# A change to a kernel

A Trainium2 kernel in raw Bass. Each change is traced through the code before it is run; then its result is given, and at the end why.

## The inputs

From the reference program:

~~~python
kernel_name = 'mk_decoder_preln_d1_seqx_r8_9d40ed'
~~~

The reference program's inputs, by name, type and shape:

~~~text
x: float32 [4, 512, 128]
ctx_1024: float32 [4, 77, 128]
L0_attn_w_norm_in: float32 [128]
L0_attn_conv_w: float32 [128, 4]
L0_attn_conv_b: float32 [128]
L0_attn_wq: float32 [128, 512]
L0_attn_wk: float32 [128, 512]
L0_attn_wv: float32 [128, 1024]
L0_attn_w_out: float32 [1024, 128]
L0_attn_w_spike: float32 [128, 512]
L0_attn_w_au: float32 [128, 64]
L0_attn_b_au: float32 [64]
L0_attn_w_ad: float32 [64, 512]
L0_attn_b_ad: float32 [512]
L0_attn_alpha_spike: float32 [1, 8, 64]
L0_attn_w_beta: float32 [128, 8]
L0_attn_b_beta: float32 [8]
L0_attn_beta_spike: float32 [1, 8, 64]
L0_attn_w_hn: float32 [8, 128]
L0_attn_w_u1: float32 [128, 64]
L0_attn_b_u1: float32 [64]
L0_attn_w_u2: float32 [64, 128]
L0_attn_b_u2: float32 [128]
L0_attn_w_ffn: float32 [128]
L0_attn_w_ff1: float32 [128, 512]
L0_attn_w_ff3: float32 [128, 512]
L0_attn_w_ff2: float32 [512, 128]
L0_xattn_Wq: float32 [128, 1024]
L0_xattn_bq: float32 [1024]
L0_xattn_Wk: float32 [128, 1024]
L0_xattn_bk: float32 [1024]
L0_xattn_Wv: float32 [128, 1024]
L0_xattn_bv: float32 [1024]
L0_xattn_Wo: float32 [1024, 128]
L0_xattn_bo: float32 [128]
L0_xattn_ln_gamma: float32 [128]
L0_xattn_ln_beta: float32 [128]
L0_ffn_k0: bool [256, 512]
L0_ffn_k1: bool [512, 512]
L0_ffn_k2: bool [512, 128]
L0_ffn_s0: float32 []
L0_ffn_s1: float32 []
L0_ffn_s2: float32 []
~~~

## The kernel

This version passes the check below. Parts that the changes do not touch are left out, as marked.

~~~python
from contextlib import ExitStack
import concourse.bass as bass
from concourse import mybir
P = 128
F32 = mybir.dt.float32
U32 = mybir.dt.uint32
U8 = mybir.dt.uint8
ACT = mybir.ActivationFunctionType
ALU = mybir.AluOpType
AX = mybir.AxisListType
VEC = {}
_at = 0
# ... lines 13 to 19 left out
def decoder_kernel(nc, x, ctx_in, vec_in, wq, wk, w_spike, wv, w_out, w_au, w_ad, w_beta, w_u1, w_u2,
                   w_ff1, w_ff3, w_ff2, Wq, Wk, Wv, Wo, k0, k1, k2, out):
    B, T, D = x.shape
    TOK = B * T
    NT = TOK // P
    DK, DV = 64, 128
# ... lines 26 to 28 left out
    LEVELS = 6
    R = w_au.shape[1]
    FT = w_ff1.shape[1] // P
    XP = Wq.shape[1] // P
    XH = 2 * XP
    S = ctx_in.shape[1]
    CTX = B * S
    assert D == P and 2 * DK == P and DV == P and T == 512 and HP == 4 and XP == 8
    ctx = ExitStack()
    with ctx:
        def sb(name, shape, dt=F32):
            return ctx.enter_context(nc.sbuf_tensor(name, shape, dt))
        def sem(name):
            return ctx.enter_context(nc.semaphore(name))
        banks = ctx.enter_context(nc.psum_tensor("banks", [P, 8 * 512], F32))
        bank = [banks[:, 512 * i:512 * i + 512] for i in range(8)]
# ... lines 45 to 61 left out
        def region(shape, of=work, cursor=used):
            n = 1
            for s in shape:
                n *= s
            flat = of[:, cursor[0]:cursor[0] + n]
            cursor[0] += n
            assert cursor[0] <= of.shape[1], cursor
            names = "abcd"[:len(shape)]
            if len(shape) == 1:
                return flat
            sizes = {c: s for c, s in zip(names[1:], shape[1:])}
            return flat.rearrange(f"p ({' '.join(names)}) -> p {' '.join(names)}", **sizes)
# ... lines 74 to 77 left out
        wbeta_rep = region([HP, 2, DK])
# ... lines 79 to 85 left out
        ROWS = P // GROUPS
# ... lines 87 to 105 left out
        rr, bh, bz, r2 = [region([NT]) for _ in range(4)]
# ... lines 107 to 115 left out
        assert NROW * DK == LEVELS * P
# ... lines 117 to 127 left out
        def by_batch(ps):
            return ps.rearrange("p (b t) -> p b t", b=B)
# ... lines 130 to 166 left out
        group_rows = [slice(ROWS * g, ROWS * g + ROWS) for g in range(GROUPS)]
        used[0] = 0
        wout_sb = region([2 * HP, D])
        ctx_sb = region([B, D])[0:S]
        rows_start = used[0]
        assert rows_start <= HP * P + HP * 2 * DK + HP * P
# ... lines 173 to 179 left out
        EA = spare_region([3, LEVELS + 1, HP, C])
# ... lines 181 to 190 left out
        tot_two = [[None] + [region([HP, C >> l]) for l in range(1, LEVELS)] for _ in range(2)]
# ... lines 192 to 253 left out
        head_rows = [slice(C * par, C * par + C) for par in range(2)]
# ... lines 255 to 258 left out
        def packed(ps, l):
            return ps[:, 0:HP * W].rearrange("p (a j t) -> p a j t", a=HP, t=1 << l)
# ... lines 261 to 263 left out
        crossed = [(par, 2 * ((par + swap) % 2) + s) for s in range(2) for swap in range(2) for par in range(2)]
        def from_head(par, hp):
            return head_rows[par], hp
        def to_time(par, hp):
            return head_rows[hp // 2], 2 * par + hp % 2
        class Round:
            def __init__(self, it):
                c = it // B
                self.it, self.b = it, it % B
                self.tok = slice(self.b * T + c * C, self.b * T + c * C + C)
                self.c = c
                self.two, self.three, self.four = it % 2, it % 3, it % 4
                self.chunk = slice(self.b * C, self.b * C + C)
# ... lines 277 to 295 left out
        with nc.Block() as block:
            @block.sync
            def _(sp):
# ... lines 299 to 314 left out
            def _(gp):
# ... lines 316 to 337 left out
                def scales(first, n, done):
                    cols = slice(first * B, (first + n) * B)
# ... lines 340 to 372 left out
                for par in range(2):
                    gp.tensor_copy(pick[:, ROWS + par:ROWS + par + 1], bdones[:, C * par:C * par + 1]).then_inc(pick_ok, 1)
# ... lines 375 to 380 left out
                for slot in range(3):
                    gp.tensor_copy(EA[:, slot, 0], eye.unsqueeze(1).broadcast_to([P, HP, C])).then_inc(zeroed, 1)
# ... lines 383 to 426 left out
            def _(ve):
# ... lines 428 to 468 left out
                def prefix(n, l):
                    ve.wait_ge(lvl_mm, n.it * LEVELS + l + 1)
                    ve.wait_ge(kq_ok, n.it * NKQ + l + 1)
                    if l == 0:
                        second = KQ[:, n.four].rearrange("p x a (j s) -> p x a j s", s=2)[:, :, :, :, 1]
                        by = aT[:, :, n.tok].rearrange("p a (j s) -> p a j s", s=2)[:, :, :, 0].unsqueeze(1)\
                            .broadcast_to([P, 2, HP, W])
                    else:
                        second = KQ[:, n.four].rearrange("p x a (j s t) -> p x a j s t", s=2, t=1 << l)[:, :, :, :, 1]
                        by = tot_two[n.two][l].rearrange("p a (j s) -> p a j s", s=2)[:, :, :, 0:1].unsqueeze(1)\
                            .broadcast_to([P, 2, HP, W >> l, 1 << l])
                        ve.wait_ge(tot_ok, n.it * NTOT + l)
                    ve.tensor_tensor(second, second, by, ALU.mult).then_inc(kq_ok, 1)
                def suffix(n, l):
# ... lines 483 to 487 left out
                    else:
                        by = tot_two[n.two][l].rearrange("p a (j s) -> p a j s", s=2)[:, :, :, 1:2]\
                            .broadcast_to([P, HP, W >> l, 1 << l])
                        ve.wait_ge(ks_ok, n.it * NKS + l)
                    ve.tensor_tensor(first, first, by, ALU.mult).then_inc(ks_ok, 1)
                def diagonal(n):
# ... lines 494 to 496 left out
                    ve.tensor_tensor(EA[:, n.three, LEVELS], diag_out, eye.unsqueeze(1).broadcast_to([P, HP, C]), ALU.mult)\
                        .then_inc(aq_ok, 1)
                    ve.wait_ge(aq_ok, n.it + 1)
                def keep(n, l):
                    late = late_mask[:, l].rearrange("p (j t) -> p j t", t=1 << l).bitcast(U32).unsqueeze(1).unsqueeze(1)\
                        .broadcast_to([P, 2, HP, W >> l, 1 << l])
                    pair = EA[:, n.three].rearrange("p e a t -> p e (a t)")[:, l:LEVELS + 1:LEVELS - l]
                    kept = pair.rearrange("p x (a j s t) -> p x a j s t", a=HP, s=2, t=1 << l)[:, :, :, :, 1]
# ... lines 505 to 515 left out
                def update(n, half):
                    ve.wait_ge(s_dec, n.it + 1)
                    ve.wait_ge(s_mm, n.it + 1)
                    heads = slice(2 * half, 2 * half + 2)
                    ve.tensor_tensor(state[:, n.b, heads, :], state[:, n.b, heads, :], value_out[:, heads], ALU.add)\
# ... lines 521 to 606 left out
                ve.tensor_copy(wbeta_rep, wbeta_sb.rearrange("p (a b) -> p a b", b=2).unsqueeze(3)
                               .broadcast_to([P, HP, 2, DK])).then_inc(gate_w, 1)
# ... lines 609 to 673 left out
            def _(pe):
# ... lines 675 to 724 left out
                def sum_squares(k, h):
# ... lines 726 to 731 left out
                    at = ROWS - norm_row(k, h)
                    for g, rows in enumerate(group_rows):
                        last = pe.matmul(bank[SS_BANK][rows, :], pick[:, at:at + ROWS], sq_buf[:, GROUPS * h + g, :],
                                         start=k <= 1 and h == 0, stop=k in (0, NPAIR - 1) and h == 1, skip_group_check=True)
                    last.then_inc(ss_mm, 1)
                def spread_norm(k, h):
# ... lines 738 to 746 left out
                    at = DK * norm_row(k, h)
                    for g, rows in enumerate(group_rows):
                        last = pe.matmul(bank[spread_bank(k, g)][:, :], spread[rows, at:at + 2 * DK],
# ... lines 750 to 825 left out
                def values(n):
                    pe.wait_ge(s_ok, n.it * 2)
                    pe.wait_ge(ksn_ok, min(n.it + 2, ROUNDS))
                    for par in range(2):
                        for half, to in enumerate(head_rows):
                            pe.matmul(value_out[to, 2 * par:2 * par + 2], hT[:, n.tok],
                                      wv_sb[:, 2 * half:2 * half + 2, par, :], start=True, stop=False,
# ... lines 833 to 848 left out
                def read_state(n, swap):
# ... lines 850 to 854 left out
                    for s in range(2):
                        for par in range(2):
                            hp = 2 * ((par + swap) % 2) + s
                            (rows, hp), (to, a) = from_head(par, hp), to_time(par, hp)
# ... lines 859 to 996 left out
            def _(ac):
                def square_rows(k):
                    ac.wait_ge(mean_ok, k + 1)
                    for b in range(B):
                        col = slice(k * B + b, k * B + b + 1)
                        last = ac.activation(hn(k)[:, b], of_pair(xn, k)[:, b], ACT.Square, bias=neg_mean[:, col],
                                             accum_out=square_sum[:, col])
# ... lines 1004 to 1009 left out
                def stairs():
                    ac.wait_ge(folded, NFOLD)
                    for g, rows in enumerate(group_rows):
                        last = ac.copy(spread[rows].rearrange("p (r d) -> p r d", d=DK),
                                       ident[rows, ROWS * g:ROWS * g + NROW].unsqueeze(2).broadcast_to([ROWS, NROW, DK]))
                    last.then_inc(spread_ok, 1)
                def normal(k):
                    ac.wait_ge(std_ok, 2 if k == 0 else 4)
                    for b in range(B):
                        col = slice(k * B + b, k * B + b + 1)
                        last = ac.activation(hn(k)[:, b], of_pair(xn, k)[:, b], ACT.Identity, bias=bh[:, col], scale=rr[:, col])
                    last.then_inc(hn_ok, 1)
                def centred(k):
                    ac.wait_ge(std_ok, 2 if k == 0 else 4)
                    for b in range(B):
                        col = slice(k * B + b, k * B + b + 1)
                        last = ac.activation(zn(k)[:, b], of_pair(xn, k)[:, b], ACT.Identity, bias=bz[:, col],
                                             scale=inv_std[:, col])
# ... lines 1028 to 1119 left out
                def keep_out(n):
                    ac.wait_ge(yout_mm, n.it + 1)
                    for par, dst in enumerate((qT, kT)):
                        ac.copy(dst[:, :, n.tok].rearrange("p (x s) t -> p s x t", s=2),
                                turned[:, 2 * par:2 * par + 2].rearrange("p s (x t) -> p s x t", x=2))\
# ... lines 1125 to 1179 left out
                soft_conv(2)
                keep_qk(4, 2)
                keep_h0(3)
                soft_conv(3)
                soft_au(2)
                keep_qk(6, 2)
                soft_au(3)
                norm_root(0)
                centred(0)
                centred(1)
                keep_z(0)
                centred(2)
                keep_z(1)
                centred(3)
                keep_z(2)
                keep_z(3)
                keep_qk(8, 4)
                soft_alpha(first[0])
                keep_qk(12, 1)
                soft_beta(first[0])
                keep_qk(13, 2)
                soft_alpha(first[1])
                keep_qk(15, 1)
                soft_beta(first[1])
                keep_qk(16, 2)
                soft_alpha(first[2])
                keep_qk(18, 2)
                soft_beta(first[2])
                keep_qk(20, 3)
                soft_alpha(first[3])
                keep_qk(23, 9)
                norm_root(1)
                for n in range(HP, NSD):
                    keep_drive(n)
                rounds(body)
        late = gates[:, :, :, :].rearrange("p g a t -> p (g a t)")
        late_at, used[0] = [0], rows_start
        def late_region(shape):
            return region(shape, late, late_at)
        wff1_sb = late_region([FT * P])
        wff3_sb = late_region([FT * P])
        wff2_sb = late_region([FT, D])
        Wq_sb = late_region([XP, P])
        Wk_sb = late_region([XP, P])
        Wv_sb = late_region([XP * P])
        Wo_sb = late_region([XP, D])
        N0 = k0.shape[1]
        F2 = N0 // P
        w0_sb = late_region([2, N0])
        w1_sb = late_region([F2, k1.shape[1]])
        w2_sb = late_region([F2, D])
        k0_sb = late_region([2 * N0 // 4]).bitcast(U8).rearrange("p (a n) -> p a n", a=2)
        k1_sb = late_region([F2 * k1.shape[1] // 4]).bitcast(U8).rearrange("p (a n) -> p a n", a=F2)
        k2_sb = late_region([F2 * D // 4]).bitcast(U8).rearrange("p (a n) -> p a n", a=F2)
        NTB = T // P
        Q2 = late_region([XP, T])
# ... lines 1236 to 1242 stand in the diff
        FH = hT[:, :].rearrange("p (f t) -> p f t", f=FT)
        smx = region([2, 3, XH])
        sq, cen, gate, y1, n0, x1, n1 = [region([T]) for _ in range(7)]
        y_t = region([T])
        sga, sgb, x2, n3 = [late_region([T]) for _ in range(4)]
        ao, n2 = sgb, sga
        u1_gate, u1_act = FH[0:R, 0], FH[0:R, 1]
        x_nat = region([T // P, D])
        s0x2 = region([1])
        s1x2 = region([1])
# ... lines 1253 to 1259 stand in the diff
            return qT[:, :, row(b)]
        def H2(b):
            return kT[:, :, row(b)]
# ... lines 1263 to 1269 stand in the diff
        n_rs, n_bc, n_out, cen_out = sem("n_rs"), sem("n_bc"), sem("n_out"), sem("cen_out")
        ff_mm, ff_sig, ff_mul, ff_ok = sem("ff_mm"), sem("ff_sig"), sem("ff_mul"), sem("ff_ok")
        ff2_mm, x1_ok, x_in = sem("ff2_mm"), sem("x1_ok"), sem("x_in")
        q2_mm, q2_ok = sem("q2_mm"), sem("q2_ok")
        cb_ok, kb_mm, kb_ok, vb_mm, vb_ok = sem("cb_ok"), sem("kb_mm"), sem("kb_ok"), sem("vb_mm"), sem("vb_ok")
        sc_mm, mx_ok, sub_done, exp_ok = sem("sc_mm"), sem("mx_ok"), sem("sub_done"), sem("exp_ok")
        turn_mm, turned_a, turned_v = sem("turn_mm"), sem("turned_a"), sem("turned_v")
        weigh_mm, xo_done, xo_late = sem("weigh_mm"), sem("xo_done"), sem("xo_late")
        row_out, kept = sem("row_out"), sem("kept")
        sum_ok, inv_ok, pr_ok = sem("sum_ok"), sem("inv_ok"), sem("pr_ok")
        wo_mm, wo_ok, x2_ok = sem("wo_mm"), sem("wo_ok"), sem("x2_ok")
        h1_mm, h1_ok, h2_mm, h2_ok = sem("h1_mm"), sem("h1_ok"), sem("h2_mm"), sem("h2_ok")
        h3_mm, y_ok, yt2_mm = sem("h3_mm"), sem("y_ok"), sem("yt2_mm")
        NORMS = 4
        CEN = 3
        TW_FF, TW_Q, TW_K, TW_V, TW_O, TW_SIGN = (16 * n for n in (3, 4, 5, 6, 7, 10))
        with nc.Block() as block:
            @block.sync
            def _(sp):
                for dst, src in ((wff1_sb, w_ff1), (wff3_sb, w_ff3),
                                 (wff2_sb, w_ff2.rearrange("(a p) d -> p a d", p=P)),
                                 (Wq_sb, Wq.rearrange("d (a n) -> d a n", a=XP)),
                                 (Wk_sb, Wk.rearrange("d (a n) -> d a n", a=XP)), (Wv_sb, Wv),
                                 (Wo_sb, Wo.rearrange("(a p) d -> p a d", p=P)),
                                 (k0_sb, k0.rearrange("(a p) n -> p a n", p=P)),
                                 (k1_sb, k1.rearrange("(a p) n -> p a n", p=P)),
                                 (k2_sb, k2.rearrange("(a p) n -> p a n", p=P))):
                    sp.dma_start(dst, src).then_inc(tw, 16)
                out_v = out.rearrange("b t d -> (b t) d").rearrange("(b n p) d -> b p n d", p=P, n=NTB)
                x_v = x.rearrange("b t d -> (b t) d").rearrange("(b n p) d -> b p n d", p=P, n=NTB)
                sp.dma_start(x_nat, x_v[0]).then_inc(x_in, 16)
                def store(b):
                    sp.wait_ge(row_out, b + 1)
                    sp.dma_start(out_v[b], y_t.rearrange("p (n d) -> p n d", n=NTB)).then_inc(kept, 16)
                for b in range(B):
                    if b + 1 < B:
                        sp.wait_ge(x1_ok, b + 1)
                        sp.dma_start(x_nat, x_v[b + 1]).then_inc(x_in, 16)
                    if b:
                        store(b - 1)
                store(B - 1)
# ... lines 1311 to 1317 stand in the diff
                gp.tensor_scalar(w2_sb, k2_sb, 2.0, -1.0, ALU.mult, ALU.add).then_inc(signs, 1)
                gp.wait_ge(signs, 3)
                gp.tensor_tensor(w0_sb[:, 0], w0_sb[:, 0], w0_sb[:, 1], ALU.subtract).then_inc(signs, 1)
                gp.tensor_scalar(s0x2, v("s0"), 2.0, None, ALU.mult).then_inc(signs, 1)
                gp.tensor_scalar(s1x2, v("s1"), 2.0, None, ALU.mult).then_inc(signs, 1)
                gp.tensor_tensor(centre_w, ident[:, :], mean_w[:, :], ALU.subtract).then_inc(signs, 1)
                def root(b, k):
                    gp.wait_ge(n_eps, b * NORMS + k + 1)
                    gp.tensor_tensor(stat[:, 1], stat[:, 0], half[:, 0:NTB], ALU.pow).then_inc(n_rs, 1)
                def normalise(b, n):
                    gp.wait_ge(inv_ok, b * NTB + n + 1)
                    gp.tensor_tensor(PR[:, n % 2], PR[:, n % 2],
                                     smx[:, n % 2, 2, :].unsqueeze(2).broadcast_to([P, XH, S]), ALU.mult)\
                        .then_inc(pr_ok, 1)
                for b in range(B):
                    root(b, 0)
                    root(b, 1)
                    for n in range(NTB):
                        normalise(b, n)
                    root(b, 2)
                    root(b, 3)
            @block.tensor
            def _(pe):
                def turn_context():
                    pe.wait_ge(ctx_ld, 16)
                    for j in range(B):
                        last = pe.transpose(bank[0][:, j * S:(j + 1) * S], ctx_sb[:, j, :], ident[0:S, 0:S])
                    last.then_inc(ctx_mm, 1)
                def centre(src):
                    pe.matmul(bank[2][:, :], centre_w, src, start=True, stop=True).then_inc(n_cen, 1)
                def mean_square(b, k):
                    pe.wait_ge(n_sq, b * NORMS + k + 1)
                    for n in range(NTB):
                        last = pe.matmul(bank[3][:, n:n + 1], sq[:, n * P:(n + 1) * P], mean_w[:, 0:1],
                                         start=True, stop=True)
                    last.then_inc(n_mm, 1)
                def spread_root(b, k):
                    pe.wait_ge(n_rs, b * NORMS + k + 1)
                    for n in range(NTB):
                        last = pe.matmul(bank[3][:, n * P:(n + 1) * P], stat[:, 1, n:n + 1].broadcast_to([P, P]),
                                         ident[:, :], start=True, stop=True)
                    last.then_inc(n_bc, 1)
                def front_u1(b):
                    if b:
                        pe.wait_ge(sub_done, b * 3 * NTB)
                    pe.matmul(bank[5][0:R, :], wu1_sb[:, :], zT[:, row(b)], start=True, stop=True).then_inc(u1_mm, 1)
                def front_out(b, heads):
                    for h in heads:
                        last = pe.matmul(bank[4][:, :], wout_sb[:, h, :], (qT, kT)[h % 2][:, h // 2, row(b)],
                                         start=h == 0, stop=h == 2 * HP - 1)
                        if h == 2 * HP - 1:
                            last.then_inc(at_mm, 1)
                def front_u2(b):
                    pe.wait_ge(u1_ok, b + 1)
                    pe.matmul(bank[5][:, :], wu2_sb[:, :], u1_act, start=True, stop=True).then_inc(u2_mm, 1)
                def connect_first(b):
# ... lines 1374 to 1378 left out
                def connect_second(b, f, ps, parts):
# ... lines 1380 to 1382 left out
                    for a in parts:
                        last = pe.matmul(ps[:, :], w1_sb[:, a, f * P:(f + 1) * P], H1(b)[:, a, :],
                                         start=a == 0, stop=a == F2 - 1)
                        if a == F2 - 1:
                            last.then_inc(h2_mm, 1)
                def connect_third(b):
                    pe.wait_ge(h2_ok, (b + 1) * F2)
                    for a in range(F2):
                        last = pe.matmul(bank[3][:, :], w2_sb[:, a, :], H2(b)[:, a, :], start=a == 0, stop=a == F2 - 1)
                    last.then_inc(h3_mm, 1)
                def turn_row(b):
                    pe.wait_ge(y_ok, b + 1)
                    for n in range(NTB):
                        last = pe.transpose(bank[3][:, n * P:(n + 1) * P], sga[:, n * P:(n + 1) * P], ident[:, :])
                    last.then_inc(yt2_mm, 1)
                def feed_forward(b):
                    pe.wait_ge(tw, TW_FF)
                    pe.wait_ge(n_out, b * NORMS + 1)
                    for f in range(FT):
                        if f == 1 and b:
                            pe.wait_ge(h1_ok, b * F2)
                        if f >= 2:
                            pe.wait_ge(ff_ok, b * FT + f - 1)
                        for j, w in enumerate((wff1_sb, wff3_sb)):
                            last = pe.matmul(bank[4 + 2 * (f % 2) + j][:, :], w[:, f * P:(f + 1) * P], n0,
                                             start=True, stop=True)
                        last.then_inc(ff_mm, 1)
                    for f in range(FT):
                        pe.wait_ge(ff_ok, b * FT + f + 1)
                        pe.matmul(bank[0][:, :], wff2_sb[:, f, :], FH[:, f, :], start=f == 0, stop=False,
                                  skip_group_check=True)
                    pe.wait_ge(x_in, b * 16 + 16)
                    for n in range(NTB):
                        last = pe.matmul(bank[0][:, n * P:(n + 1) * P], x_nat[:, n, :], ident[:, :],
                                         start=False, stop=True, skip_group_check=True)
                    last.then_inc(ff2_mm, 1)
                def keys(b):
                    pe.wait_ge(tw, TW_V)
                    pe.wait_ge(ctx_ok, 1)
                    for a in range(XP):
                        if a == 4 and b:
                            pe.wait_ge(h2_ok, (b - 1) * F2 + 1)
                        last = pe.matmul(bank[a // 4][:, (a % 4) * S:(a % 4 + 1) * S], Wk_sb[:, a, :],
                                         ctxT[:, b], start=True, stop=True)
                    last.then_inc(kb_mm, 1)
                def queries(b):
                    pe.wait_ge(n_out, b * NORMS + 2)
                    for a in range(XP):
                        if a >= 3:
                            pe.wait_ge(q2_ok, b * XP + a - 2)
                        pe.matmul(bank[4 + a % 3][:, :], Wq_sb[:, a, :], n1, start=True, stop=True).then_inc(q2_mm, 1)
                def context_values(b):
                    pe.wait_ge(cb_ok, b + 1)
                    pe.wait_ge(cen_out, b * CEN + 1)
                    for j in range(2):
                        last = pe.matmul((bank[2], bank[7])[j][0:S, :], cb, Wv_sb[:, j * 512:(j + 1) * 512],
                                         start=True, stop=True)
                    last.then_inc(vb_mm, 1)
# ... lines 1441 to 1452 stand in the diff
                    for q in (2 * half_of, 2 * half_of + 1):
                        done = turned_a if q % 2 == 0 else turned_v
                        if i or half_of:
                            pe.wait_ge(done, 2 * i + half_of)
                        for h in range(4):
                            last = pe.transpose(bank[q % 2][0:S, h * P:(h + 1) * P], PR[:, n % 2, 4 * q + h, :], ident[:, :])
                        last.then_inc(turn_mm, 1)
                def weigh(b, n):
                    i = b * NTB + n
                    pe.wait_ge(turned_a, 2 * i + 2)
                    pe.wait_ge(turned_v, 2 * i + 2)
                    if i:
                        pe.wait_ge(xo_done, 2 * i - b)
                    if b and n == 0:
                        pe.wait_ge(xo_late, b)
# ... lines 1468 to 1474 stand in the diff
                    pe.wait_ge(xo_late, b + 1)
                    for a in range(XP):
                        last = pe.matmul(bank[0][:, :], Wo_sb[:, a, :], XO[:, a, :], start=a == 0, stop=a == XP - 1)
                    last.then_inc(wo_mm, 1)
                def whole(b, f):
                    connect_second(b, f, bank[3], range(F2))
                def turn_over(n, ps):
                    for _ in range(n):
                        pe.matmul(ps[:, :], ident[:, :], zT[:, 0:T], start=True, stop=True, skip_group_check=True)
                for b in range(B + 1):
                    done, now = b - 1, b < B
                    if now:
                        if b == 0:
                            front_u1(b)
                            turn_context()
                            pe.wait_ge(wout_ok, 2 * HP)
                        front_out(b, (0,))
                    else:
                        turn_over(1, bank[4])
                    if b:
                        project_out(done)
                        if now:
                            front_u1(b)
                        pe.wait_ge(wo_ok, b)
                        pe.wait_ge(signs, 7)
                        centre(ao)
                    if now:
                        front_out(b, (1,))
                    else:
                        turn_over(1, bank[4])
                    if b:
                        if b >= 2:
                            pe.wait_ge(row_out, b - 1)
                        mean_square(done, 2)
                    if now:
                        front_out(b, (2, 3))
                    else:
                        turn_over(2, bank[4])
                    if b:
                        spread_root(done, 2)
                    if now:
                        front_out(b, (4, 5))
                    else:
                        turn_over(2, bank[4])
                    if b:
                        pe.wait_ge(x2_ok, b)
                        pe.wait_ge(cen_out, done * CEN + 2)
                        centre(x2)
                    if now:
                        front_out(b, (6,))
                    else:
                        turn_over(1, bank[4])
                    if b:
                        mean_square(done, 3)
                    if now:
                        front_out(b, (7,))
# ... lines 1531 to 1554 left out
                    if now:
# ... lines 1556 to 1564 left out
                        pe.wait_ge(q2_ok, (b + 1) * XP)
# ... lines 1566 to 1576 left out
                    for n in range(NTB):
                        if now:
                            turn_weights(b, n, 0)
                            if n + 2 < NTB:
                                scores(b, n + 2)
                            turn_weights(b, n, 1)
                        if b:
                            if n == 0:
                                whole(done, 3)
                            if n == 1:
                                connect_third(done)
                            if n == 2:
                                turn_row(done)
                        elif n < 2:
                            turn_over(2, bank[3])
                        if now:
                            if n == 0:
                                pe.wait_ge(vb_ok, b * 2 + 2)
                            weigh(b, n)
            @block.scalar
            def _(ac):
                def square(src, b, k):
                    if b or k:
                        ac.wait_ge(n_mm, b * NORMS + k)
                    ac.activation(sq, src, ACT.Square).then_inc(n_sq, 1)
                def keep_centred(b, k):
                    ac.wait_ge(n_cen, b * CEN + k)
                    square(bank[2][:, :], b, k)
                    if k == 1:
                        if b:
                            ac.wait_ge(n_out, b * NORMS)
                    else:
                        ac.wait_ge(n_out, b * NORMS + k)
                    ac.copy(cen, bank[2][:, :]).then_inc(cen_out, 1)
                def front_sig(b):
                    ac.wait_ge(u1_mm, b + 1)
                    ac.activation(u1_gate, bank[5][0:R, :], ACT.Sigmoid, bias=v("b_u1", 0, R)).then_inc(u1_sig, 1)
                def front_gate(b):
                    ac.wait_ge(u2_mm, b + 1)
                    if b:
                        ac.wait_ge(y1_ok, b)
                    ac.activation(gate, bank[5][:, :], ACT.Sigmoid, bias=v("b_u2")).then_inc(gate_ok, 1)
                def keep_first(b, f):
                    ac.wait_ge(h1_mm, b * F2 + f + 1)
                    ac.activation(H1(b)[:, f, :], bank[(6, 7, 0, 1)[f]][:, :], ACT.Relu, scale=s0x2).then_inc(h1_ok, 1)
                def keep_second(b, f):
                    ac.wait_ge(h2_mm, b * F2 + f + 1)
                    ac.activation(H2(b)[:, f, :], bank[3 if f else 1][:, :], ACT.Relu, scale=s1x2).then_inc(h2_ok, 1)
                def feed_sig(b):
                    for f in range(FT):
                        ac.wait_ge(ff_mm, b * FT + f + 1)
                        if f == 0 and b:
                            ac.wait_ge(x2_ok, b)
                        if f >= 2:
                            ac.wait_ge(ff_ok, b * FT + f - 1)
                        ac.activation((sga, sgb)[f % 2], bank[4 + 2 * (f % 2)][:, :], ACT.Sigmoid).then_inc(ff_sig, 1)
                def keep_keys(b):
                    ac.wait_ge(kb_mm, b + 1)
                    for j in range(2):
# ... lines 1636 to 1642 stand in the diff
                def keep_values(b):
                    ac.wait_ge(vb_mm, b + 1)
                    for j in range(2):
                        ac.copy(VB[:, j * 512:(j + 1) * 512], (bank[2], bank[7])[j][0:S, :]).then_inc(vb_ok, 1)
                def exponent(b, n):
                    ac.wait_ge(sub_done, (b * NTB + n) * 3 + 3)
                    ac.activation(PR[:, n % 2], PR[:, n % 2], ACT.Exp, scale=DK ** -0.5).then_inc(exp_ok, 1)
                def keep_turned(b, n, q):
                    i = b * NTB + n
                    if i:
                        ac.wait_ge(weigh_mm, i)
                    ac.wait_ge(turn_mm, i * 4 + q + 1)
                    ac.copy(PT[:, 4 * q:4 * q + 4, :], bank[0][0:S, :].rearrange("p (h t) -> p h t", h=4))\
                        .then_inc(turned_a, 1)
                def keep_weighed(b, n):
                    ac.wait_ge(weigh_mm, b * NTB + n + 1)
                    for j in range(2 if n + 1 < NTB else 1):
                        for a in range(4):
                            last = ac.activation(XO[:, 4 * j + a, n * P:(n + 1) * P],
                                                 (bank[2], bank[7])[j][:, a * P:(a + 1) * P], ACT.Identity,
                                                 bias=v("bv", 4 * j + a))
                        last.then_inc(xo_done, 1)
                def keep_row(b):
                    ac.wait_ge(yt2_mm, b + 1)
# ... lines 1667 to 1673 stand in the diff
                        front_sig(b)
                    if b == 0:
                        ac.wait_ge(ctx_mm, 1)
                        ac.copy(ctxT, bank[0][:, 0:B * S].rearrange("p (b s) -> p b s", b=B)).then_inc(ctx_ok, 1)
                    if b:
                        keep_centred(done, 2)
                        keep_centred(done, 3)
                    if now:
                        front_gate(b)
                    if b:
                        keep_first(done, 0)
                        keep_first(done, 1)
                    if now:
                        ac.wait_ge(y1_ok, b + 1)
                        square(y1, b, 0)
                    if b:
                        keep_first(done, 2)
                        keep_first(done, 3)
                    if now:
                        if b:
                            ac.wait_ge(vb_mm, b)
                        ac.copy(cb, ctxT[:, b]).then_inc(cb_ok, 1)
                        feed_sig(b)
                    if b:
                        keep_second(done, 0)
                    if now:
                        keep_centred(b, 1)
                        keep_keys(b)
                        keep_values(b)
                        for a in range(XP):
                            ac.wait_ge(q2_mm, b * XP + a + 1)
                            ac.activation(Q2[:, a, :], bank[4 + a % 3][:, :], ACT.Identity, bias=v("bq", a)).then_inc(q2_ok, 1)
                        exponent(b, 0)
                    if b:
                        keep_second(done, 1)
                        keep_second(done, 2)
                    if now:
                        exponent(b, 1)
                    for n in range(NTB):
                        if now:
                            keep_turned(b, n, 0)
                            if n:
                                keep_weighed(b, n - 1)
                            keep_turned(b, n, 2)
                        if b and n == 0:
                            keep_second(done, 3)
                        if now and n + 2 < NTB:
                            exponent(b, n + 2)
                        if b and n == 2:
                            keep_row(done)
                    if now:
                        keep_weighed(b, NTB - 1)
            @block.vector
            def _(ve):
                def factors(b, k):
                    ve.wait_ge(n_mm, b * NORMS + k + 1)
                    ve.tensor_scalar(stat[:, 0], bank[3][:, 0:NTB], EPS[k], None, ALU.add).then_inc(n_eps, 1)
                    if k:
                        ve.wait_ge(cen_out, b * CEN + k)
                    ve.wait_ge(n_bc, b * NORMS + k + 1)
                def front_act(b):
                    ve.wait_ge(u1_sig, b + 1)
                    ve.scalar_tensor_tensor(u1_act, bank[5][0:R, :], v("b_u1", 0, R), u1_gate,
                                            ALU.add, ALU.mult).then_inc(u1_ok, 1)
                def front_y1(b):
                    ve.wait_ge(gate_ok, b + 1)
                    ve.wait_ge(at_mm, b + 1)
                    ve.tensor_tensor(gate, gate, bank[4][:, :], ALU.mult).then_inc(gated, 1)
                    ve.wait_ge(gated, b + 1)
                    ve.tensor_tensor(y1, gate, zT[:, row(b)], ALU.add).then_inc(y1_ok, 1)
                def add_attention(b):
                    ve.wait_ge(wo_mm, b + 1)
                    ve.scalar_tensor_tensor(ao, bank[0][:, :], v("bo"), n1, ALU.add, ALU.add).then_inc(wo_ok, 1)
                def after_attention(b):
                    factors(b, 2)
                    if b:
                        ve.wait_ge(yt2_mm, b)
                    ve.scalar_tensor_tensor(n2, cen, v("ln_gamma"), bank[3][:, :], ALU.mult, ALU.mult)\
                        .then_inc(n_out, 1)
                    ve.wait_ge(n_out, b * NORMS + 3)
                    ve.scalar_tensor_tensor(x2, n2, v("ln_beta"), x1, ALU.add, ALU.add).then_inc(x2_ok, 1)
                    factors(b, 3)
                    ve.tensor_tensor(n3, cen, bank[3][:, :], ALU.mult).then_inc(n_out, 1)
                def feed_forward(b):
                    factors(b, 0)
                    ve.scalar_tensor_tensor(n0, y1, v("w_ffn"), bank[3][:, :], ALU.mult, ALU.mult).then_inc(n_out, 1)
                    for f in range(FT):
                        g = (sga, sgb)[f % 2]
                        ve.wait_ge(ff_sig, b * FT + f + 1)
                        ve.tensor_tensor(g, g, bank[4 + 2 * (f % 2)][:, :], ALU.mult).then_inc(ff_mul, 1)
                        ve.wait_ge(ff_mul, b * FT + f + 1)
                        ve.tensor_tensor(FH[:, f, :], g, bank[5 + 2 * (f % 2)][:, :], ALU.mult).then_inc(ff_ok, 1)
                    ve.wait_ge(ff2_mm, b + 1)
                    ve.tensor_tensor(x1, y1, bank[0][:, :], ALU.add).then_inc(x1_ok, 1)
                    factors(b, 1)
                    ve.tensor_tensor(n1, cen, bank[3][:, :], ALU.mult).then_inc(n_out, 1)
                def less_max(b, n):
# ... lines 1771 to 1784 stand in the diff
                    ve.wait_ge(exp_ok, i + 1)
                    ve.tensor_reduce(smx[:, n % 2, 1, :], PR[:, n % 2], AX.X, ALU.add).then_inc(sum_ok, 1)
                    ve.wait_ge(sum_ok, i + 1)
                    ve.reciprocal(smx[:, n % 2, 2, :], smx[:, n % 2, 1, :]).then_inc(inv_ok, 1)
                def keep_turned(b, n, q):
                    i = b * NTB + n
                    if i:
                        ve.wait_ge(weigh_mm, i)
                    ve.wait_ge(turn_mm, i * 4 + q + 1)
                    ve.tensor_copy(PT[:, 4 * q:4 * q + 4, :],
                                   bank[1][0:S, :].rearrange("p (h t) -> p h t", h=4)).then_inc(turned_v, 1)
                def keep_weighed_late(b):
                    ve.wait_ge(weigh_mm, (b + 1) * NTB)
                    for a in range(4):
                        last = ve.tensor_scalar(XO[:, 4 + a, (NTB - 1) * P:], bank[7][:, a * P:(a + 1) * P],
                                                v("bv", 4 + a), None, ALU.add)
                    last.then_inc(xo_late, 1)
                def keep_y(b):
                    ve.wait_ge(h3_mm, b + 1)
                    ve.scalar_tensor_tensor(sga, bank[3][:, :], v("s2"), x2, ALU.mult, ALU.add).then_inc(y_ok, 1)
                for b in range(B + 1):
                    done, now = b - 1, b < B
                    if b:
                        add_attention(done)
                    if now:
                        front_act(b)
                    if b:
                        after_attention(done)
                    if now:
                        front_y1(b)
                        feed_forward(b)
                        less_max(b, 0)
                        inverse_sum(b, 0)
                        less_max(b, 1)
                        for n in range(NTB):
                            keep_turned(b, n, 1)
                            if n + 1 < NTB:
                                inverse_sum(b, n + 1)
                            keep_turned(b, n, 3)
                            if n + 2 < NTB:
                                less_max(b, n + 2)
                            if b and n == 1:
                                keep_y(done)
                        keep_weighed_late(b)
                    else:
                        keep_y(done)
_OUT = "out_dram"
def pack_vectors(a, np):
    rows = {
        "conv_w": a["L0_attn_conv_w"], "conv_b": a["L0_attn_conv_b"][:, None],
        "w_norm": a["L0_attn_w_norm_in"][:, None], "b_ad": a["L0_attn_b_ad"].reshape(-1, P).T,
        "alpha_spike": a["L0_attn_alpha_spike"].reshape(-1, P).T,
        "beta_spike": a["L0_attn_beta_spike"].reshape(-1, P).T,
        "b_au": a["L0_attn_b_au"][:, None], "b_u1": a["L0_attn_b_u1"][:, None],
        "b_u2": a["L0_attn_b_u2"][:, None], "w_hn": a["L0_attn_w_hn"].T,
        "w_ffn": a["L0_attn_w_ffn"][:, None],
# ... lines 1841 to 1848 left out
    for name, (at, n) in VEC.items():
        r = rows[name]
        packed[:r.shape[0], at:at + n] = r
# ... lines 1852 to 1872 left out
~~~

## The check

Each version is built for the chip and then run in the instruction-level simulator with its race detector on. The run must end, and the outputs must be finite and agree with the reference within bounds. A version can fail by a data race, a semaphore race, a deadlock, NaN or inf, wrong values, a read of memory that it has not written, or a refusal by the build. The simulator fills memory that was never written with NaN and refuses most reads of bytes that still belong to an earlier tile.

## Change 1, to the kernel above

~~~diff
--- before.py
+++ after.py
@@ -1236,7 +1236,7 @@
         XO = Q2
         ctxT = region([B, S])
         cb = region([S])
-        KB = region([XP, 2, S])
+        KB = region([XP, S])
         VB = region([XH * DK])[0:S]
         PR = region([2, XH, S])
         PT = region([XH, P])[0:S]
@@ -1253,7 +1253,10 @@
         EPS = (1e-6, 1e-5, 1e-5, 1e-5)
         centre_w = region([P])
         stat = region([2, NTB])
-        NP3 = [(0, 3), (3, 3), (6, 2)]
+        EVEN = [6, 7, 0, 1, 2, 3, 4, 5]
+        PLACES = [(5, 6, 6), (4, 0, 6), (6, 12, 4)]
+        def place(a, par):
+            return (4 + par, a, 6 * par + a) if a < 6 else (6, 2 * par + a - 6, 12 + 2 * par + a - 6)
         def row(b):
             return slice(b * T, b * T + T)
         def H1(b):
@@ -1263,7 +1266,7 @@
         tw = sem("tail_w")
         signs = sem("signs")
         ctx_mm, ctx_ok = sem("ctx_mm"), sem("ctx_ok")
-        kb_zero = sem("kb_zero")
+        sc_even = sem("sc_even")
         at_mm, u1_mm, u1_sig, u1_ok = sem("at_mm"), sem("u1_mm"), sem("u1_sig"), sem("u1_ok")
         u2_mm, gate_ok, gated, y1_ok = sem("u2_mm"), sem("gate_ok"), sem("gated"), sem("y1_ok")
         n_cen, n_sq, n_mm, n_eps = sem("n_cen"), sem("n_sq"), sem("n_mm"), sem("n_eps")
@@ -1311,7 +1314,6 @@
                 sp.wait_ge(kept, 16 * B)
             @block.gpsimd
             def _(gp):
-                gp.memset(KB, 0.0).then_inc(kb_zero, 1)
                 gp.wait_ge(tw, TW_SIGN)
                 gp.tensor_scalar(w0_sb, k0_sb, 2.0, -1.0, ALU.mult, ALU.add).then_inc(signs, 1)
                 gp.tensor_scalar(w1_sb, k1_sb, 2.0, -1.0, ALU.mult, ALU.add).then_inc(signs, 1)
@@ -1441,12 +1443,18 @@
                 def scores(b, n):
                     if b or n:
                         pe.wait_ge(sub_done, (b * NTB + n) * 3)
-                    for j, (a0, na) in enumerate(NP3):
-                        for a in range(na):
-                            last = pe.matmul(bank[4 + j][:, a * 2 * S:(a + 1) * 2 * S],
-                                             Q2[:, a0 + a, n * P:(n + 1) * P],
-                                             KB[:, a0 + a].rearrange("p x s -> p (x s)"), start=True, stop=True)
-                        last.then_inc(sc_mm, 1)
+                    for pair in zip(EVEN, range(XP)):
+                        for par, a in enumerate(pair):
+                            rows = slice(DK * par, DK * par + DK)
+                            at, col, _ = place(a, par)
+                            if (a, par) == (6, 1):
+                                pe.wait_ge(sc_even, b * NTB + n + 1)
+                            last = pe.matmul(bank[at][:, col * S:(col + 1) * S], Q2[rows, a, n * P:(n + 1) * P],
+                                             KB[rows, a], start=True, stop=True)
+                            if (a, par) in ((5, 1), (5, 0), (7, 1)):
+                                last.then_inc(sc_mm, 1)
+                            if (a, par) == (7, 0):
+                                last.then_inc(sc_even, 1)
                 def turn_weights(b, n, half_of):
                     i = b * NTB + n
                     pe.wait_ge(pr_ok, i + 1)
@@ -1468,7 +1476,7 @@
                     for h in range(XH):
                         a, par = h // 2, h % 2
                         last = pe.matmul((bank[2], bank[7])[a // 4][DK * par:DK * par + DK, (a % 4) * P:(a % 4 + 1) * P],
-                                         VB[:, h * DK:(h + 1) * DK], PT[:, h, :], start=True, stop=True)
+                                         VB[:, h * DK:(h + 1) * DK], PT[:, place(a, par)[2], :], start=True, stop=True)
                     last.then_inc(weigh_mm, 1)
                 def project_out(b):
                     pe.wait_ge(xo_done, (b + 1) * (2 * NTB - 1))
@@ -1636,7 +1644,7 @@
                         for par in range(2):
                             rows = slice(DK * par, DK * par + DK)
                             for a in range(4):
-                                last = ac.activation(KB[rows, 4 * j + a, par, :],
+                                last = ac.activation(KB[rows, 4 * j + a, :],
                                                      bank[j][rows, a * S:(a + 1) * S], ACT.Identity,
                                                      bias=vec[rows, VEC["bk"][0] + 4 * j + a:VEC["bk"][0] + 4 * j + a + 1])
                             last.then_inc(kb_ok, 1)
@@ -1667,7 +1675,6 @@
                     if b:
                         ac.wait_ge(kept, 16 * b)
                     ac.copy(y_t, bank[3][:, :]).then_inc(row_out, 1)
-                ac.wait_ge(kb_zero, 1)
                 for b in range(B + 1):
                     done, now = b - 1, b < B
                     if now:
@@ -1771,14 +1778,14 @@
                     i = b * NTB + n
                     if i >= 2:
                         ve.wait_ge(turn_mm, (i - 1) * 4)
-                    for j, (a0, na) in enumerate(NP3):
-                        heads = slice(2 * a0, 2 * (a0 + na))
-                        ps = bank[4 + j][:, 0:2 * na * S].rearrange("p (h s) -> p h s", s=S)
+                    for j, (at, p0, np_) in enumerate(PLACES):
+                        heads = slice(p0, p0 + np_)
+                        ps = bank[at][:, 0:np_ * S].rearrange("p (h s) -> p h s", s=S)
                         ve.wait_ge(sc_mm, i * 3 + j + 1)
                         ve.tensor_reduce(smx[:, n % 2, 0, heads], ps, AX.X, ALU.max).then_inc(mx_ok, 1)
                         ve.wait_ge(mx_ok, i * 3 + j + 1)
                         ve.tensor_tensor(PR[:, n % 2, heads, :], ps,
-                                         smx[:, n % 2, 0, heads].unsqueeze(2).broadcast_to([P, 2 * na, S]),
+                                         smx[:, n % 2, 0, heads].unsqueeze(2).broadcast_to([P, np_, S]),
                                          ALU.subtract).then_inc(sub_done, 1)
                 def inverse_sum(b, n):
                     i = b * NTB + n
~~~

### Trace

1. Hunks in order.
 - `KB` shrinks from `region([XP, 2, S])` to `region([XP, S])`, so `VB`, `PR`, `PT` and later regions of `work` move down.
 - `NP3` goes; `EVEN`, `PLACES` and `place(a, par)` arrive. They map a head to a bank (4, 5, 6), a column and a head position.
 - Semaphore `kb_zero` is replaced by `sc_even`.
 - GpSimd loses its memset of `KB`.
 - `scores` becomes 16 half-height matmuls into banks 4 to 6, signalling `sc_mm` three times and `sc_even` once.
 - `weigh` reads `PT[:, place(a, par)[2], :]`.
 - `keep_keys` writes `KB[rows, 4 * j + a, :]`.
 - ScalarE loses its wait on `kb_zero`.
 - `less_max` iterates over `PLACES`.

2. `KB` bytes: who writes them before the first read? `keep_keys` runs j in 0..1, par in 0..1, a in 0..3, writing `KB[rows, 4 * j + a, :]` with rows 0-63 or 64-127. That is all 128 partitions of all 8 blocks, so nothing is left for a memset to cover. The old zero halves existed only because a 128-row contraction had to cancel the other head. The new contraction takes `Q2[rows, a, ...]` against `KB[rows, a]`, 64 rows each, so zeros are not needed. The count of `kb_ok` increments stays at four per b. The caller's wait on it is in lines left out and is not altered. Shapes agree: [64, S] on both sides of the activation.

3. Region shift: the later regions now occupy bytes that the old `KB` or its followers held, so no byte outside the old tail layout is newly touched. The shift is XP*S fp32 elements, which keeps 4-byte alignment. The total only shrinks.

4. Removed `kb_zero`: its one increment (the memset) and its one printed wait (`ac.wait_ge(kb_zero, 1)`) go together. GpSimd now opens with `gp.wait_ge(tw, TW_SIGN)`, which depends only on sync DMAs.

5. `scores` by hand. `zip(EVEN, range(8))` gives (6,0), (7,1), (0,2), (1,3), (2,4), (3,5), (4,6), (5,7). With par 0 first in each pair, the (a, par) order and target are:
 (6,0) bank 6 col 0; (0,1) bank 5 col 0; (7,0) bank 6 col 1, `sc_even`+1; (1,1) bank 5 col 1; (0,0) bank 4 col 0; (2,1) bank 5 col 2; (1,0) bank 4 col 1; (3,1) bank 5 col 3; (2,0) bank 4 col 2; (4,1) bank 5 col 4; (3,0) bank 4 col 3; (5,1) bank 5 col 5, `sc_mm`+1; (4,0) bank 4 col 4; wait `sc_even`; (6,1) bank 6 col 2; (5,0) bank 4 col 5, `sc_mm`+1; (7,1) bank 6 col 3, `sc_mm`+1.
 All 16 heads appear once, no column is shared, and a bank holds at most 6*S columns, as the old 3*2*S did.

6. Row tiles: par 0 uses array rows 0-63 and par 1 rows 64-127, so neighbours can run concurrently. The Trainium skill's PSUM page says that two TensorE writes from different row tiles of one tiling mode into one bank and quadrant collide. Do any two meet? Bank 4 gets only par 0 and bank 5 only par 1. Bank 6 gets (6,0), (7,0) from the lower tile and (6,1), (7,1) from the upper. Between them stands `pe.wait_ge(sc_even, b * NTB + n + 1)`, and the increment is attached to matmul (7,0) itself, so it marks completion. (6,0) precedes (7,0) and matmuls complete in program order by the TensorE page. The collision inside one call is closed.

7. Across calls: can the next call's (6,0) meet the previous (7,1) in bank 6? The call opens with `pe.wait_ge(sub_done, (b * NTB + n) * 3)`. For i = 1 that is 3: all three subtractions of i = 0, the last of which waited for `sc_mm` 3, raised by (7,1). For b = 1, n = 0 it is 3*NTB, the full count. The first call at b = 0 has no predecessor, and `pe.wait_ge(q2_ok, (b + 1) * XP)` covers evacuation of the query matmuls that use banks 4 to 6.

8. `sc_even` counts: one increment per call; calls come in order n = 0, 1, then n + 2. The first wait is for 1 after one increment, the middle (b = 0, n = 2) for 3, the last for B*NTB. The increment is always issued 11 matmuls before its wait on the same queue, so no deadlock. Only one instruction per call raises it.

9. `sc_mm` order against the reader. `PLACES = [(5, 6, 6), (4, 0, 6), (6, 12, 4)]`, with waits `i * 3 + j + 1`. The first increment comes from (5,1), the last write of bank 5; the second from (5,0), the last of bank 4; the third from (7,1), the last of bank 6. Could concurrent row tiles raise them out of order? The TensorE page states that packed matmuls start and end in program order, so j = 0, 1, 2 pair with banks 5, 4, 6. VectorE reading bank 5 while PE still writes 4 and 6 is on another bank. In bank 6, par 0 writes are also complete before (6,1) begins.

10. Head positions. Bank 5 column a is (a, 1), placed at 6 + a: p0 = 6. Bank 4 column a is position a: p0 = 0. Bank 6 columns 0..3 are (6,0), (7,0), (6,1), (7,1), at positions 12, 13, 14, 15. These are `12 + 2 * par + a - 6`: for (6,1) 14, for (7,1) 15. `smx`, `PR`, the exponent, the sums and `normalise` all run by position, and `turn_weights` puts `PR[..., 4 * q + h]` into `PT` position `4 * q + h`. `weigh` takes `VB` by true head h and `PT` by `place(a, par)[2]`, so (0,1) reads position 6 and (7,0) reads 13. Output rows and blocks stay by true head. The values agree.

11. `PT` completeness: `weigh` waits `turned_a` and `turned_v` at 2i + 2, so all 16 positions of trip i are written before any permuted read. Overwriting is held by `weigh_mm`, as before.

12. Reordering of bank 4 and 5 readers: does a later PE write rely on bank 4 being read first? `front_u1` in bank 5 waits `sub_done` at b*3*NTB. `front_out(b, (0,))` writes bank 4 earlier, without that wait. By then PE has passed `pe.wait_ge(pr_ok, i + 1)` for the last trip. `pr_ok` follows `inv_ok`, `sum_ok`, `exp_ok` and the full `sub_done`. So every score bank has been read. That chain also covers later uses of banks 4 to 6.

13. Overwrite of `KB` for b + 1: `keep_keys` waits `kb_mm`, raised by matmuls issued after all scores of b. In-order completion means the reads are over. `XO = Q2` is written for slice n only after `weigh(b, n)`, which is behind the scores of n.

14. Operand legality: stationary [64, 128] and moving [64, S] both start at partition 0 or both at 64; the output spans 128 partitions from 0 within one bank. Start 64 is a row-tile position the TensorE page allows. Every matmul has `start=True, stop=True`, so clearing bits in the bank loses no accumulated sum. VectorE takes one PSUM tensor per instruction, with `smx` in SBUF, and the broadcast shape [P, np_, S] equals `ps`.

15. Weighing: the riskiest new access is the upper-row-tile write of (6,1) into bank 6, shared with the lower tile. `pe.wait_ge(sc_even, b * NTB + n + 1)` closes it within a call and `sub_done` between calls. The permutation is consistent at writer and reader, and the removed memset has no remaining consumer. No fault is found; the remaining doubt lies in the unprinted `kb_ok` wait and unprinted users of the removed names. The forecast is a pass.

Verdict before the run: it passes the check (chance of passing: 88 in 100).

### Result

The version passed the check. It also gave the right result on a Trainium2 chip.

## Why change 1 passed

A near version failed with a data race:

~~~text
PsumBankConflict: PSUM bank conflict (core 0): PE WRITE(banks) and the earlier PE WRITE(banks) both use PSUM bank 6, partitions 0-31, and nothing orders them: the earlier instruction is PE instruction #7787 and engine PE is only synchronized with PE instructions through #7784. PSUM collision: two Tensor Engine matmuls from different row tiles (stationary operands at SBUF partitions 0 and 64, tiling mode 64x128) write the same PSUM bank quadrant (partitions 0-127 and 0-127) without ordering. The PE array runs different row tiles of one tiling mode concurrently; on trn2 this is NRT error 1004 (PSUM_COLLISION) at 4 or more fp32 columns per matmul and silently wrong sums at 1-2 columns.
[cut]
~~~

From that version to this one:

~~~diff
--- before.py
+++ after.py
@@ -1267,4 +1267,5 @@
         signs = sem("signs")
         ctx_mm, ctx_ok = sem("ctx_mm"), sem("ctx_ok")
+        sc_even = sem("sc_even")
         at_mm, u1_mm, u1_sig, u1_ok = sem("at_mm"), sem("u1_mm"), sem("u1_sig"), sem("u1_ok")
         u2_mm, gate_ok, gated, y1_ok = sem("u2_mm"), sem("gate_ok"), sem("gated"), sem("y1_ok")
@@ -1447,8 +1448,12 @@
                             rows = slice(DK * par, DK * par + DK)
                             at, col, _ = place(a, par)
+                            if (a, par) == (6, 1):
+                                pe.wait_ge(sc_even, b * NTB + n + 1)
                             last = pe.matmul(bank[at][:, col * S:(col + 1) * S], Q2[rows, a, n * P:(n + 1) * P],
                                              KB[rows, a], start=True, stop=True)
                             if (a, par) in ((5, 1), (5, 0), (7, 1)):
                                 last.then_inc(sc_mm, 1)
+                            if (a, par) == (7, 0):
+                                last.then_inc(sc_even, 1)
                 def turn_weights(b, n, half_of):
                     i = b * NTB + n
~~~

The riskiest place is bank 6. `place` sends heads (6, 0), (7, 0), (6, 1) and (7, 1) there. Their operands `Q2[rows, a, ...]` and `KB[rows, a]` start at partition 0 for `par` 0 and at 64 for `par` 1, so two row tiles write one bank across all 128 output partitions. The deciding rule is on the skill page about PSUM and in the message: different row tiles of one tiling mode may not write one bank and quadrant without ordering.

Banks 4 and 5 each take one row tile. In bank 6, (7, 0) is the third matmul and carries `last.then_inc(sc_even, 1)`. Before (6, 1), the fourteenth, stands `pe.wait_ge(sc_even, b * NTB + n + 1)`. Across calls, `pe.wait_ge(sub_done, (b * NTB + n) * 3)` separates (7, 1) from the next (6, 0).

The near version lacks only the `sc_even` semaphore, wait and increment. Its message names bank 6, stationary partitions 0 and 64 and tiling mode 64x128. It gives no heads; the pair is likely a `par` 0 write, (6, 0) or (7, 0), and (6, 1).

The old kernel used 128-row operands with zero-padded `KB`, hence one row tile. `weigh` applies `place` when reading `PT`, so the permuted heads return to their true `VB` blocks.

The trace in hindsight. Step 6 decided it: it named the bank 6 meeting of two row tiles and the `sc_even` wait that orders it; step 7 closed the meeting between calls, and step 10 the head permutation. In step 8, "11 matmuls before its wait" holds counting (7, 0) itself; ten stand between it and the wait. Step 7's use of the `q2_ok` wait, step 8's call order for n = 0 and 1, and step 2's `kb_ok` wait rest on left-out lines. The pass shows no fault there in the simulator; the chip run gave the right result.

To carry over. When full-height matmuls are split into half-height ones at partitions 0 and 64, list which PSUM bank and quadrant each row tile writes, and for any bank and quadrant that both write in one tiling mode find a completion wait or an explicit drain between the last write of one and the first of the other, within a call and between calls.
